# A change to a kernel

A Trainium2 kernel in Tile. Each change is traced through the code before it is run; then its result is given, and at the end why.

## The reference

~~~python
import numpy as np
import jax
import jax.numpy as jnp
def _softmax(x, axis=-1):
    return jax.nn.softmax(x, axis=axis)
def _gelu(x):
    return jax.nn.gelu(x, approximate=True)
def _silu(x):
    return jax.nn.silu(x)
def _sigmoid(x):
    return jax.nn.sigmoid(x)
def _layernorm(x, axis=-1, eps=1e-5):
    m = jnp.mean(x, axis=axis, keepdims=True)
    v = jnp.var(x, axis=axis, keepdims=True)
    return (x - m) / jnp.sqrt(v + eps)
def _scatter_add(tgt, idx, src, axis=0):
    return tgt.at[idx].add(src)
def _segment_sum(src, seg, n):
    return jax.ops.segment_sum(src, seg, n)
kernel_name = 'mk_adj_resnorm_d1_adj_512_30ed13'
def setup_inputs(seed: int = 0):
    np.random.seed(seed)
    _w = jnp.asarray
    def _rec_inputs():
        import jax
        import jax.numpy as jnp
        _gk = jax.random.key(seed)
        x = -0.0002928 + 1 * jax.random.normal(jax.random.fold_in(_gk, 1), (4096, 512), jnp.float32)
        _w = (1.0 + jnp.arange(4096, dtype=jnp.float32)) ** -0.5
        _w = _w / _w.mean()
        _pij = jnp.clip(0.00390625 * _w[:, None] * _w[None, :], 0.0, 1.0)
        _a = jax.random.uniform(jax.random.fold_in(_gk, 2), (4096, 4096)) < _pij
        _a = jnp.logical_or(_a, jnp.eye(4096, dtype=bool))
        _af = _a.astype(jnp.float32)
        _af = _af * jax.random.uniform(jax.random.fold_in(_gk, 3), (4096, 4096), jnp.float32, 0.05, 1e+09)
        adj = _af
        return x, adj
    x, adj = _rec_inputs()
    def _L0_gnn_setup():
        import jax, jax.numpy as jnp
        import numpy as np
        N_HEADS = 4
        N_HIDDEN = 512
        SLOPE = 0.01
        NEG = -1000000000.0
        key = jax.random.key(seed)
        k1, k2, k3, k4 = jax.random.split(key, 4)
        N, F_IN = (8192, 512)
        h = jax.random.normal(k1, (N, F_IN), dtype=jnp.float32)
        W = jax.random.normal(k2, (F_IN, N_HIDDEN * N_HEADS), dtype=jnp.float32) * 0.05
        a = jax.random.normal(k3, (N_HEADS, 2 * N_HIDDEN, 1), dtype=jnp.float32) * 0.05
        adj_mat = jnp.where(jax.random.uniform(k4, (N, N)) < 0.01, 0.0, NEG).astype(jnp.float32)
        return {'h': h, 'adj_mat': adj_mat, 'W': W, 'a': a}
    _L0_gnn_all = _L0_gnn_setup()
    _L0_gnn_in = {k: v for k, v in _L0_gnn_all.items() if k in ('W', 'a', )}
    del _L0_gnn_all
    return {
        "x": x,
        "adj": adj,
        "L0_gnn_W": _L0_gnn_in["W"],
        "L0_gnn_a": _L0_gnn_in["a"],
    }
def reference(x, adj, L0_gnn_W, L0_gnn_a):
    import jax
    import jax.numpy as jnp
    def _L0_gnn_ref(h, adj_mat, W, a):
        import jax, jax.numpy as jnp
        import numpy as np
        N_HEADS = 4
        N_HIDDEN = 512
        SLOPE = 0.01
        NEG = -1000000000.0
        N = h.shape[0]
        ht = (h @ W).reshape(N, N_HEADS, N_HIDDEN).transpose(1, 0, 2)
        a_src = a[:, :N_HIDDEN, 0]
        a_dst = a[:, N_HIDDEN:, 0]
        src = jnp.einsum('hnd,hd->hn', ht, a_src)
        dst = jnp.einsum('hnd,hd->hn', ht, a_dst)
        e = jax.nn.leaky_relu(src[:, :, None] + dst[:, None, :], SLOPE) + adj_mat[None]
        att = jax.nn.softmax(e, axis=-1)
        h_prime = jnp.einsum('hij,hjd->hid', att, ht)
        return h_prime.mean(axis=0)
    x = _layernorm(x + _L0_gnn_ref(x, adj, L0_gnn_W, L0_gnn_a), axis=-1)
    return x
~~~

## The kernel

This version passes the check below.

~~~python
from contextlib import ExitStack
import concourse.bass as bass
import concourse.tile as tile
from concourse import mybir
from concourse.bass import ds, ts
from concourse.masks import make_identity
from concourse._compat import with_exitstack
F32 = mybir.dt.float32
BF16 = mybir.dt.bfloat16
U32 = mybir.dt.uint32
I32 = mybir.dt.int32
AF = mybir.ActivationFunctionType
OP = mybir.AluOpType
AX = mybir.AxisListType
SLOPE = 0.01
EPS = 1e-5
LOWEST = -3.4028234663852886e38
HINTED = tuple(getattr(mybir.EngineType, name) for name in ("PE", "Activation", "DVE", "Pool"))
P = 128
C = 512
E = 32
E_EARLY = 16
E_LAST = 64
EARLY = 18
LAST = 4
SKIP = 8192
TABLED = range(1, 21)
@with_exitstack
def gat_resnorm_kernel(
    ctx: ExitStack,
    tc: tile.TileContext,
    x: bass.AP,
    adj: bass.AP,
    W: bass.AP,
    a: bass.AP,
    out: bass.AP,
):
    nc = tc.nc
    N, D = x.shape
    H = a.shape[0]
    KB = D // P
    NB = N // P
    ctx.enter_context(tc.manual_schedule())
    keep = ctx.enter_context(tc.tile_pool(name="keep", bufs=1))
    ident = keep.tile([P, P], F32, name="ident")
    n_bad = keep.tile([1, NB], I32, name="n_bad")
    any_bad = keep.tile([1, 1], I32, name="any_bad")
    leading_rows(tc, x, adj, W, a, out, ident, n_bad, any_bad)
    flag = nc.values_load(any_bad[0:1, 0:1], min_val=0, max_val=N)
    with tc.If(flag > 0, preferred_fallthrough_block=True, label="general"):
        general(tc, x, adj, W, a, out, ident, n_bad)
@with_exitstack
def leading_rows(ctx, tc, x, adj, W, a, out, ident, n_bad, any_bad):
    nc = tc.nc
    N, D = x.shape
    H = a.shape[0]
    KB, NB = D // P, N // P
    RB = NB - 1
    AHEAD = 5
    Q = 4
    PIECES = 4
    LATE = NB - Q
    BEHIND = LATE - Q
    landing = ctx.enter_context(tc.tile_pool(name="landing", bufs=1))
    landing.tile([P, 56], F32, name="pad")
    hold = landing.tile([P, NB, D], F32, name="hold")
    a_rows = landing.tile([2 * H, D], F32, name="a_rows")
    adj_pool = ctx.enter_context(tc.tile_pool(name="adj_pool", bufs=AHEAD + 1))
    y_pool = ctx.enter_context(tc.tile_pool(name="y_pool", bufs=6))
    lead_pool = ctx.enter_context(tc.tile_pool(name="lead_pool", bufs=1))
    LEADS = (8, 8, LAST)
    once = ctx.enter_context(tc.tile_pool(name="once", bufs=1))
    small = ctx.enter_context(tc.tile_pool(name="small", bufs=5))
    rows = ctx.enter_context(tc.tile_pool(name="rows", bufs=2))
    psum = ctx.enter_context(tc.tile_pool(name="psum", bufs=5, space=bass.MemoryType.PSUM))
    adj_rows = adj[P:, :].rearrange("(p nb) m -> nb p m", nb=RB)
    spans = ((E_EARLY, 0, EARLY), (E, EARLY, NB - LAST), (E_LAST, NB - LAST, NB))
    adj_segs = {e: adj.rearrange("n (s e) -> (n s) e", e=e) for e, _, _ in spans}
    x_rows = x[P:, :].rearrange("(p nb) d -> p nb d", nb=RB)
    out_rows = out[P:, :].rearrange("(p nb) d -> p nb d", nb=RB)
    w_blocks = W.rearrange("(p kb) (h d) -> p (kb h) d", p=P, h=H)
    w_at = NB - KB * H
    w_sum = once.tile([P, KB, D], F32, name="w_sum")
    adj_t = {}
    def pieces(ib):
        return PIECES if ib == NB - 1 else 2 if ib >= LATE else 1
    def load_adj(ib):
        if 0 <= ib < NB:
            t = adj_t[ib] = adj_pool.tile([P, N], F32, name="adj_t")
            n = pieces(ib)
            for k in range(n):
                rows_of = adj_rows[ib - 1] if ib else adj[:P, :]
                nc.sync.dma_start(t[:, ts(k, N // n)], rows_of[:, ts(k, N // n)])
    def load_x(lo, n):
        if lo == 0:
            nc.sync.dma_start(hold[:, 0, :], x[:P, :])
            lo, n = 1, n - 1
        if n:
            nc.sync.dma_start(hold[:, ds(lo, n), :], x_rows[:, ds(lo - 1, n), :])
    def load_w(kb, n):
        nc.sync.dma_start(hold[:, ds(w_at + kb * H, n * H), :], w_blocks[:, ds(kb * H, n * H), :])
    load_adj(0)
    for s in range(2):
        for h in range(0, H, H // 2):
            nc.scalar.dma_start(
                a_rows[ds(s * H + h, H // 2), :], a[ds(h, H // 2), ts(s, D), :].rearrange("h d o -> h (d o)")
            )
    for kb in range(0, KB, 2):
        load_w(kb, 2)
        load_adj(kb // 2 + 1)
    load_x(0, 1)
    for ib in range(KB // 2 + 1, AHEAD):
        load_adj(ib)
    load_x(1, Q - 1)
    make_identity(nc, ident)
    first = once.tile([P, NB], U32, name="first")
    for e, lo, hi in spans:
        if lo == 0:
            nc.gpsimd.iota(first[:, 0:1], pattern=[[0, 1]], base=0, channel_multiplier=N // e)
            lo = 1
        nc.gpsimd.iota(
            first[:, lo:hi], pattern=[[N // e, hi - lo]], base=(P + lo - 1) * N // e,
            channel_multiplier=RB * N // e,
        )
    ones = once.tile([P, P], F32, name="ones")
    nc.gpsimd.memset(ones, 1.0)
    width = once.tile([P, len(spans)], U32, name="width")
    for k, (e, _, _) in enumerate(spans):
        nc.gpsimd.iota(width[:, k : k + 1], pattern=[[0, 1]], base=e, channel_multiplier=0)
    power = once.tile([P, 4], F32, name="power")
    nc.gpsimd.memset(power, -0.5)
    eps = once.tile([P, 1], F32, name="eps")
    nc.gpsimd.memset(eps, EPS)
    zero = once.tile([P, 1], F32, name="zero")
    nc.gpsimd.memset(zero, 0.0)
    nth = once.tile([P, 1], I32, name="nth")
    nc.gpsimd.iota(nth, pattern=[[0, 1]], base=-1, channel_multiplier=-1)
    minus = once.tile([P, 1], F32, name="minus")
    nc.gpsimd.tensor_copy(minus, nth)
    ident_b = once.tile([P, P], BF16, name="ident_b")
    nc.gpsimd.tensor_copy(ident_b, ident)
    minus_b = once.tile([P, P], BF16, name="minus_b")
    nc.gpsimd.tensor_scalar(minus_b, ident, -1.0, None, op0=OP.mult)
    top = once.tile([P, NB, 8], F32, name="top")
    inner = once.tile([P, NB, 8], F32, name="inner")
    xx = once.tile([P, NB], F32, name="xx")
    nm = once.tile([P, NB], F32, name="nm")
    sd = once.tile([P, NB], F32, name="sd")
    lead_by = once.tile([P, 1], F32, name="lead_by")
    def span_of(ib):
        return next(k for k, (_, lo, hi) in enumerate(spans) if lo <= ib < hi)
    seg_of, at_of, lead_of, y_t, yt_of, o_ps = {}, {}, {}, {}, {}, {}
    low_of, pick_of = {}, {}
    def segment_maxima(ib, lo, hi):
        e = spans[span_of(ib)][0]
        if lo == 0:
            seg_of[ib] = small.tile([P, N // e], F32, name=f"seg{e}", bufs=2)
        n = max(pieces(ib), 2)
        for k in range(lo * n // PIECES, hi * n // PIECES):
            nc.vector.tensor_reduce(
                seg_of[ib][:, ts(k, N // e // n)],
                adj_t[ib][:, ts(k, N // n)].rearrange("p (s e) -> p s e", e=e), axis=AX.X, op=OP.max,
            )
    def find_segment(ib):
        seg = seg_of.pop(ib)
        nc.vector.max(out=top[:, ib, :], in_=seg)
        at = at_of[ib] = small.tile([P, 8], U32, name="at")
        nc.vector.max_index(at, top[:, ib, :], seg)
        if ib < NB - 1:
            fetch_segment(ib)
    def fetch_segment(ib):
        at = at_of.pop(ib)
        row = small.tile([P, 1], U32, name="row")
        nc.gpsimd.tensor_tensor(row, at[:, 0:1], first[:, ib : ib + 1], op=OP.add)
        k = span_of(ib)
        e = spans[k][0]
        lead = lead_pool.tile([P, e], F32, name=f"lead{e}", bufs=LEADS[k])
        nc.gpsimd.indirect_dma_start(
            out=lead, out_offset=None, in_=adj_segs[e],
            in_offset=bass.IndirectOffsetOnAxis(ap=row[:, :1], axis=0),
        )
        lead_of[ib] = lead
        if ib < NB - 1:
            start = at_of[ib] = small.tile([P, 1], U32, name="start")
            if ib in TABLED:
                away = small.tile([P, 1], F32, name="away")
                nc.gpsimd.tensor_scalar(away, at[:, 0:1], float(P // e), float(SKIP), op0=OP.is_lt, op1=OP.mult)
                nc.gpsimd.tensor_scalar(start, at[:, 0:1], float(e), away, op0=OP.mult, op1=OP.add)
            else:
                nc.gpsimd.tensor_tensor(start, at[:, 0:1], width[:, k : k + 1], op=OP.mult)
    def clear_rows(ib):
        y = y_t[ib] = y_pool.tile([P, D], F32, name="y")
        nc.scalar.copy(y, zero.to_broadcast([P, D]))
    def gather_rows(ib, col):
        if ib not in TABLED:
            y = y_t[ib] = y_pool.tile([P, D], F32, name="y")
            nc.gpsimd.indirect_dma_start(
                out=y, out_offset=None, in_=x,
                in_offset=bass.IndirectOffsetOnAxis(ap=col[:, :1], axis=0),
            )
            return
        nc.gpsimd.indirect_dma_start(
            out=y_t[ib], out_offset=None, in_=x,
            in_offset=bass.IndirectOffsetOnAxis(ap=col[:, :1], axis=0),
            bounds_check=N - 1, oob_is_err=False,
        )
        low = low_of[ib] = small.tile([P, 1], BF16, name="low")
        nc.gpsimd.tensor_scalar(low, col, float(SKIP - 1), float(SKIP - 1), op0=OP.max, op1=OP.subtract)
    def find_inner(ib):
        nc.vector.max(out=inner[:, ib, :], in_=lead_of[ib])
    def find_column(ib):
        if ib < BEHIND:
            find_inner(ib)
        within = small.tile([P, 8], U32, name="within")
        nc.vector.max_index(within, top[:, ib, :], lead_of[ib])
        col = small.tile([P, 1], U32, name="col")
        nc.gpsimd.tensor_tensor(col, at_of.pop(ib), within[:, 0:1], op=OP.add)
        gather_rows(ib, col)
    def find_column_in_row(ib):
        col = small.tile([P, 8], U32, name="col")
        nc.vector.max_index(col, top[:, ib, :], adj_t[ib])
        gather_rows(ib, col)
    def turned_rows(y):
        tp = psum.tile([P, KB, P], F32, name="tp", bufs=2)
        for kb in range(KB):
            nc.tensor.transpose(tp[:, kb, :], y[:, ds(kb, P, KB)], ident)
        yt = rows.tile([P, KB, P], F32, name="yt")
        nc.scalar.copy(yt, tp)
        return yt
    def turn(ib):
        yt_of[ib] = turned_rows(y_t.pop(ib))
    def residual(ib):
        start = ib not in o_ps
        if start:
            o_ps[ib] = psum.tile([P, D], F32, name="o")
        nc.tensor.matmul(o_ps[ib], ident, hold[:, ib, :], start=start, stop=False)
    def products(ib, lo=0, hi=KB):
        start = ib not in o_ps
        if start:
            o_ps[ib] = psum.tile([P, D], F32, name="o")
        for kb in range(lo, hi):
            nc.tensor.matmul(
                o_ps[ib], yt_of[ib][:, kb, :], w_sum[:, kb, :],
                start=(start and kb == 0), stop=(kb == KB - 1),
            )
    z = [once.tile([P, D], BF16, name=f"z{k}") for k in range(3)]
    of_table = {}
    def fill_table():
        yt = turned_rows(hold[:, 0, :])
        o = psum.tile([P, D], F32, name="o")
        for kb in range(KB):
            nc.tensor.matmul(o, yt[:, kb, :], w_sum[:, kb, :], start=(kb == 0), stop=(kb == KB - 1))
        whole = of_table[0] = rows.tile([P, D], F32, name="sq")
        nc.scalar.copy(whole, o)
        nc.scalar.copy(z[0], o)
    def split_table():
        for k in range(1, 3):
            o = psum.tile([P, D], F32, name="o")
            nc.tensor.matmul(o, ident, of_table[0], start=True, stop=False)
            for part in range(k):
                nc.tensor.matmul(o, minus_b, z[part], start=False, stop=(part == k - 1))
            nc.scalar.copy(z[k], o)
    def spread(ib):
        where = psum.tile([P, P], F32, name="px", bufs=1)
        nc.tensor.matmul(where, low_of.pop(ib).to_broadcast([P, P]), ident_b, start=True, stop=True)
        off = rows.tile([P, P], F32, name="off")
        nc.scalar.activation(off, where, AF.Square, bias=minus)
        pick = pick_of[ib] = rows.tile([P, P], BF16, name="pick")
        nc.scalar.activation(pick, off, AF.Relu, bias=1.0, scale=-1.0)
    def from_table(ib):
        start = ib not in o_ps
        if start:
            o_ps[ib] = psum.tile([P, D], F32, name="o")
        pick = pick_of.pop(ib)
        for k in range(3):
            nc.tensor.matmul(o_ps[ib], pick, z[k], start=(start and k == 0), stop=False)
    def row_norm(ib):
        sq = rows.tile([P, D], F32, name="sq")
        nc.scalar.activation(sq, hold[:, ib, :], AF.Square, accum_out=xx[:, ib : ib + 1])
    def put_by(ib):
        if ib == BEHIND:
            o_ps["by"] = adj_pool.tile([P, N // D, D], F32, name="adj_t")
        nc.scalar.copy(o_ps["by"][:, ib - BEHIND, :], o_ps.pop(ib))
    def add_x(engine, ib):
        o = o_ps[ib] = o_ps["by"][:, ib - BEHIND, :]
        engine.tensor_add(o, o, hold[:, ib, :])
    def stats(ib):
        o, i = o_ps[ib], slice(ib, ib + 1)
        sq = rows.tile([P, D], F32, name="sq")
        nc.scalar.activation(sq, o, AF.Identity, scale=-1.0 / D, accum_out=nm[:, i])
        sq = rows.tile([P, D], F32, name="sq")
        nc.scalar.activation(sq, o, AF.Square, bias=nm[:, i], accum_out=sd[:, i])
    def parked_stats(ib):
        o, i = o_ps.pop(ib), slice(ib, ib + 1)
        nc.scalar.activation(hold[:, ib, :], o, AF.Identity, scale=-1.0 / D, accum_out=nm[:, i])
        sq = rows.tile([P, D], F32, name="sq")
        nc.scalar.activation(sq, hold[:, ib, :], AF.Square, bias=nm[:, i], scale=-float(D), accum_out=sd[:, i])
    def rstd(i):
        nc.gpsimd.tensor_scalar(sd[:, i], sd[:, i], 1.0 / D, EPS, op0=OP.mult, op1=OP.add)
        nc.gpsimd.tensor_tensor(sd[:, i], sd[:, i], power[:, : i.stop - i.start], op=OP.pow)
        nc.gpsimd.tensor_mul(nm[:, i], nm[:, i], sd[:, i])
        if i.stop <= BEHIND:
            nc.gpsimd.tensor_scalar(sd[:, i], sd[:, i], -float(D), None, op0=OP.mult)
    def finish(ib):
        i = slice(ib, ib + 1)
        o = hold[:, ib, :] if ib < BEHIND else o_ps.pop(ib)
        nc.scalar.activation(hold[:, ib, :], o, AF.Identity, bias=nm[:, i], scale=sd[:, i])
    def residual_in_halves(ib):
        o_ps[ib] = [psum.tile([P, D // 2], F32, name="o") for _ in range(2)]
        for k, o in enumerate(o_ps[ib]):
            nc.tensor.matmul(o, ident, hold[:, ib, ts(k, D // 2)], start=True, stop=False)
    def products_of_half(ib, k):
        for kb in range(KB):
            nc.tensor.matmul(
                o_ps[ib][k], yt_of[ib][:, kb, :], w_sum[:, kb, ts(k, D // 2)],
                start=False, stop=(kb == KB - 1),
            )
    mean_var, rt = {}, {}
    def moments(ib):
        if ib < NB - 1:
            st = small.tile([P, nc.vector.BN_STATS_DIM], F32, name="st", bufs=2)
            nc.vector.bn_stats(st, o_ps[ib])
        else:
            st = halves_st
        mv = mean_var[ib] = small.tile([P, nc.vector.BN_AGGR_DIM], F32, name="mv", bufs=3)
        nc.vector.bn_aggr(mv, st)
        r = rt[ib] = sd[:, ib : ib + 1]
        nc.scalar.activation(r, mv[:, 1:2], AF.Sqrt, bias=eps)
    def factor(ib, shift=False):
        nc.vector.reciprocal(rt[ib], rt[ib])
        if shift:
            nc.vector.scalar_tensor_tensor(
                nm[:, ib : ib + 1], mean_var[ib][:, 0:1], -1.0, rt[ib], op0=OP.mult, op1=OP.mult
            )
    def normalise(ib, o, columns=slice(0, D)):
        nc.vector.tensor_scalar(
            hold[:, ib, columns], o, mean_var[ib][:, 0:1], rt[ib], op0=OP.subtract, op1=OP.mult
        )
    halves_st = once.tile([P, 2, nc.vector.BN_STATS_DIM], F32, name="halves_st")
    def stats_of_half(ib, k):
        nc.vector.bn_stats(halves_st[:, k, :], o_ps[ib][k])
    def finish_in_halves(ib):
        halves, i = o_ps.pop(ib), slice(ib, ib + 1)
        normalise(ib, halves[0], slice(0, D // 2))
        nc.scalar.activation(hold[:, ib, D // 2 :], halves[1], AF.Identity, bias=nm[:, i], scale=sd[:, i])
    def store(queue, lo, n):
        if lo == 0:
            queue.dma_start(out[:P, :], hold[:, 0, :])
            lo, n = 1, n - 1
        queue.dma_start(out_rows[:, ds(lo - 1, n), :], hold[:, ds(lo, n), :])
    def mean_of_heads(kb):
        o = psum.tile([P, D], F32, name="o")
        for h in range(H):
            nc.tensor.matmul(o, ident, hold[:, w_at + kb * H + h, :], start=(h == 0), stop=(h == H - 1))
        nc.scalar.activation(w_sum[:, kb, :], o, AF.Copy, scale=1.0 / H)
    vn = once.tile([P, 1], F32, name="vn")
    ww = once.tile([P, KB * H], F32, name="ww")
    aa = once.tile([2 * H, 1], F32, name="aa")
    def square_sum_of_w(k):
        sq = rows.tile([P, D], F32, name="sq")
        nc.scalar.activation(sq, hold[:, w_at + k, :], AF.Square, accum_out=ww[:, k : k + 1])
    def square_sums_of_a():
        sq = rows.tile([P, D], F32, name="sq")
        nc.scalar.activation(sq[: 2 * H, :], a_rows, AF.Square, accum_out=aa)
    n2 = once.tile([P, 2 * H], F32, name="n2")
    of_norms = {}
    def head_norms(part):
        if part == 0:
            each = once.tile([2 * H, 2 * H], F32, name="each")
            nc.vector.tensor_scalar_mul(each, ident[: 2 * H, : 2 * H], aa)
            pw = of_norms[0] = psum.tile([P, KB * H + 2 * H], F32, name="px", bufs=1)
            nc.tensor.matmul(pw[:, : KB * H], ones, ww, start=True, stop=True)
            nc.tensor.matmul(pw[:, KB * H :], ones[: 2 * H, :], each, start=True, stop=True)
        elif part == 1:
            pw = of_norms[0]
            w2 = once.tile([P, H], F32, name="w2")
            nc.vector.tensor_reduce(
                w2, pw[:, : KB * H].rearrange("p (k h) -> p h k", h=H), axis=AX.X, op=OP.add
            )
            for s in range(2):
                nc.vector.tensor_mul(n2[:, ts(s, H)], pw[:, ds(KB * H + s * H, H)], w2)
            nc.scalar.activation(n2, n2, AF.Sqrt)
        else:
            both = once.tile([P, H], F32, name="both")
            nc.vector.tensor_add(both, n2[:, :H], n2[:, H:])
            nc.vector.tensor_reduce(vn, both, axis=AX.X, op=OP.max)
    xg = once.tile([1, 1], F32, name="xg")
    of_bound = {}
    def bound(part):
        if part == 0:
            xm = once.tile([P, 1], F32, name="xm")
            nc.vector.tensor_reduce(xm, xx, axis=AX.X, op=OP.max)
            px = of_bound[0] = psum.tile([1, P], F32, name="px", bufs=1)
            nc.tensor.transpose(px, xm, ident)
        elif part == 1:
            nc.vector.tensor_reduce(xg, of_bound[0], axis=AX.X, op=OP.max)
        elif part == 2:
            pb = of_bound[2] = psum.tile([P, 1], F32, name="px", bufs=1)
            nc.tensor.matmul(pb, ones[0:1, :], xg, start=True, stop=True)
        else:
            nc.vector.tensor_mul(lead_by, of_bound[2], vn)
            nc.vector.tensor_scalar(lead_by, lead_by, 1.05, 110.0, op0=OP.mult, op1=OP.add)
    gap = once.tile([P, NB], F32, name="gap")
    def test():
        a1 = top[:, :, 0]
        nc.vector.tensor_tensor(gap, top[:, :, 1], inner[:, :, 1], op=OP.max)
        size = once.tile([P, NB], F32, name="size")
        nc.vector.scalar_tensor_tensor(size, a1, -1.0, a1, op0=OP.mult, op1=OP.max)
        nc.vector.tensor_sub(gap, a1, gap)
        nc.vector.tensor_scalar(size, size, -(2.0 ** -22), lead_by, op0=OP.mult, op1=OP.subtract)
        nc.vector.scalar_tensor_tensor(gap, gap, 0.9999, size, op0=OP.mult, op1=OP.add)
        nc.vector.tensor_scalar(gap, gap, 0.0, None, op0=OP.is_gt)
    def count():
        pg = psum.tile([1, NB], F32, name="px", bufs=1)
        nc.tensor.matmul(pg, ones[:, 0:1], gap, start=True, stop=True)
        return pg
    def report(pg):
        nc.vector.tensor_scalar(n_bad, pg, -1.0, float(P), op0=OP.mult, op1=OP.add)
        total = once.tile([1, 1], F32, name="total")
        nc.vector.tensor_reduce(total, pg, axis=AX.X, op=OP.add)
        nc.vector.tensor_scalar(any_bad, total, -1.0, float(N), op0=OP.mult, op1=OP.add)
    x_at = {lo - 1 - lo // (5 * Q): (lo, Q) for lo in range(Q, BEHIND, Q)}
    squares = list(range(KB * H))
    squares_at = {t: 2 if t < 7 else 1 for t in range(3, 15)}
    COLUMN, PROJECT, STATS, FINISH = 2, 3, 4, 8
    END = (*range(1, 3), *range(5, 20))
    for t in range(NB):
        if t == NB // 2:
            tc.mark_branch_hint_location("general", engines=HINTED)
        if t in x_at:
            load_x(*x_at[t])
        if t + AHEAD == NB - 1:
            load_x(LATE, Q)
        load_adj(t + AHEAD)
        middle = 1 if t == NB - 1 else 2
        segment_maxima(t, 0, middle)
        if t >= COLUMN and t not in END and t != COLUMN + 1:
            find_column(t - COLUMN)
        segment_maxima(t, middle, PIECES)
        if t == NB - 1:
            for ib in (BEHIND, BEHIND + 2):
                load_x(ib, 2)
        find_segment(t)
        if t in END:
            find_column(t - 1 if t <= COLUMN else t - COLUMN)
        if t + 1 in TABLED:
            clear_rows(t + 1)
        if t >= FINISH and t % Q == 0:
            rstd(slice(t - FINISH, t - FINISH + Q))
        if t < 2:
            mean_of_heads(t)
        elif t == 2:
            mean_of_heads(2)
            mean_of_heads(3)
            fill_table()
        if t == 0:
            square_sums_of_a()
        if t in (24, 26, 28):
            head_norms((t - 24) // 2)
        ib = t - PROJECT
        if t == NB - 1:
            for late in range(LATE, NB):
                row_norm(late)
        if t == NB - 2:
            residual(LATE)
            residual(LATE + 1)
        if ib >= 0:
            if ib in TABLED:
                spread(ib)
            turn(ib)
            if ib > BEHIND:
                products(ib - 1, KB - 1, KB)
            if ib < BEHIND:
                residual(ib)
            if ib in TABLED:
                from_table(ib)
            products(ib, 0, KB if ib < BEHIND else KB - 1)
            if ib == 0:
                split_table()
        for _ in range(squares_at.get(t, 0)):
            square_sum_of_w(squares.pop(0))
        if t >= BEHIND + STATS:
            put_by(t - STATS)
        elif t >= STATS:
            row_norm(t - STATS)
            parked_stats(t - STATS)
        if t > FINISH:
            finish(t - FINISH - 1)
    finish(BEHIND - 1)
    for ib in range(BEHIND, LATE):
        row_norm(ib)
    nc.scalar.activation(xx, xx, AF.Sqrt)
    for ib in range(0, 2 * Q, Q):
        store(nc.sync, ib, Q)
    for ib in range(2 * Q, 4 * Q, 2):
        store(nc.sync, ib, 2)
    for ib in range(4 * Q, BEHIND, Q):
        store(nc.sync, ib, Q)
    add_x(nc.gpsimd, BEHIND)
    find_column(NB - 2)
    fetch_segment(NB - 1)
    add_x(nc.gpsimd, BEHIND + 1)
    find_column_in_row(NB - 1)
    add_x(nc.gpsimd, BEHIND + 2)
    products(LATE, KB - 1, KB)
    turn(NB - 3)
    residual_in_halves(NB - 1)
    products(NB - 3, 0, 1)
    stats(BEHIND)
    bound(0)
    moments(LATE)
    bound(1)
    products(NB - 3, 1, KB - 1)
    bound(2)
    stats(BEHIND + 1)
    factor(LATE)
    normalise(LATE, o_ps.pop(LATE))
    for ib in range(BEHIND, NB):
        find_inner(ib)
    bound(3)
    test()
    turn(NB - 2)
    stats(BEHIND + 2)
    rstd(slice(BEHIND, BEHIND + 3))
    products(NB - 3, KB - 1, KB)
    pg = count()
    products(NB - 2, 0, KB - 1)
    report(pg)
    moments(NB - 3)
    factor(NB - 3)
    normalise(NB - 3, o_ps.pop(NB - 3))
    turn(NB - 1)
    products(NB - 2, KB - 1, KB)
    add_x(nc.vector, LATE - 1)
    finish(BEHIND)
    finish(BEHIND + 1)
    moments(LATE - 1)
    finish(BEHIND + 2)
    products_of_half(NB - 1, 0)
    products_of_half(NB - 1, 1)
    nc.vector.tensor_add(hold[:, NB - 2, :], o_ps[NB - 2], hold[:, NB - 2, :])
    o_ps[NB - 2] = hold[:, NB - 2, :]
    moments(NB - 2)
    factor(LATE - 1, shift=True)
    finish(LATE - 1)
    stats_of_half(NB - 1, 0)
    factor(NB - 2)
    normalise(NB - 2, o_ps.pop(NB - 2))
    stats_of_half(NB - 1, 1)
    moments(NB - 1)
    factor(NB - 1, shift=True)
    finish_in_halves(NB - 1)
    for ib, n in ((LATE, 2), (BEHIND, 2), (BEHIND + 2, 2), (NB - 2, 1)):
        store(nc.sync, ib, n)
    store(nc.sync, NB - 1, 1)
@with_exitstack
def general(ctx, tc, x, adj, W, a, out, ident, n_bad):
    nc = tc.nc
    N, D = x.shape
    KB, NB, NCH, Q = D // P, N // P, N // C, C // P
    RB = NB - 1
    H = a.shape[0]
    const = ctx.enter_context(tc.tile_pool(name="const", bufs=1))
    x_sb = const.tile([P, NB, D], F32, name="x_sb")
    dst_b = const.tile([P, H, N], F32, name="dst_b")
    src = const.tile([P, NB, H], F32, name="src")
    w_sb = const.tile([P, KB, H * D], F32, name="w_sb")
    x_blocks = x.rearrange("(nb p) d -> p nb d", p=P)
    w_blocks = W.rearrange("(kb p) m -> p kb m", p=P)
    with ExitStack() as pre:
        alone = pre.enter_context(tc.tile_pool(name="all", bufs=1))
        sd_all = alone.tile([2 * H, N], F32, name="sd_all")
        v = alone.tile([P, KB, 2 * H], F32, name="v")
        a_rows = alone.tile([2 * H, D], F32, name="a_rows_g")
        at_d = alone.tile([P, KB, 2 * H], F32, name="at_d")
        two = pre.enter_context(tc.tile_pool(name="two", bufs=2))
        pps = pre.enter_context(tc.tile_pool(name="pps", bufs=2, space=bass.MemoryType.PSUM))
        for g in range(NCH):
            nc.gpsimd.dma_start(x_sb[:, ts(g, Q), :], x_blocks[:, ts(g, Q), :])
        for kb in range(KB):
            nc.gpsimd.dma_start(w_sb[:, kb, :], w_blocks[:, kb, :])
        for s in range(2):
            nc.gpsimd.dma_start(a_rows[ts(s, H), :], a[:, ts(s, D), :].rearrange("h d o -> h (d o)"))
        ps = pps.tile([P, KB, P], F32, name="ps_x")
        for k in range(KB):
            nc.tensor.transpose(ps[:, k, : 2 * H], a_rows[:, ts(k, P)], ident[: 2 * H, : 2 * H])
        nc.scalar.copy(at_d, ps[:, :, : 2 * H])
        for kb in range(KB):
            for h in range(H):
                ps = pps.tile([P, KB, P], F32, name="ps_x")
                for k in range(KB):
                    nc.tensor.transpose(ps[:, k, :], w_sb[:, kb, ds(h * D + k * P, P)], ident)
                wt = two.tile([P, KB, P], F32, name="wt")
                nc.scalar.copy(wt, ps)
                pv = pps.tile([P, 2], F32, name="ps_s")
                for k in range(KB):
                    nc.tensor.matmul(
                        pv, wt[:, k, :], at_d[:, k, h : 2 * H : H], start=(k == 0), stop=(k == KB - 1)
                    )
                nc.vector.tensor_copy(v[:, kb, h : 2 * H : H], pv)
        for g in range(NCH):
            xT = two.tile([P, KB, C], F32, name="xT")
            for q in range(Q):
                ps = pps.tile([P, KB, P], F32, name="ps_x")
                for kb in range(KB):
                    nc.tensor.transpose(ps[:, kb, :], x_sb[:, g * Q + q, ts(kb, P)], ident)
                nc.scalar.copy(xT[:, :, ts(q, P)], ps)
            ps = pps.tile([2 * H, C], F32, name="ps_sd")
            for kb in range(KB):
                nc.tensor.matmul(ps, v[:, kb, :], xT[:, kb, :], start=(kb == 0), stop=(kb == KB - 1))
            sd = sd_all[:, ts(g, C)]
            nc.vector.tensor_copy(sd, ps)
            for h in range(H):
                pb = pps.tile([P, C], F32, name="ps_b")
                one_hot = ident[: 2 * H, H + h : H + h + 1].to_broadcast([2 * H, P])
                nc.tensor.matmul(pb, one_hot, sd, start=True, stop=True)
                nc.vector.tensor_copy(dst_b[:, h, ts(g, C)], pb)
        for ib in range(NB):
            pt = pps.tile([P, 2 * H], F32, name="ps_s")
            rows_of = sd_all[:, ds(P + ib - 1, P, RB)] if ib else sd_all[:, :P]
            nc.tensor.transpose(pt, rows_of, ident[: 2 * H, : 2 * H])
            nc.vector.tensor_copy(src[:, ib, :], pt[:, :H])
    score = ctx.enter_context(tc.tile_pool(name="score", bufs=1))
    turned = ctx.enter_context(tc.tile_pool(name="turned", bufs=2))
    stat = ctx.enter_context(tc.tile_pool(name="stat", bufs=2))
    psum = ctx.enter_context(tc.tile_pool(name="psum_g", bufs=2, space=bass.MemoryType.PSUM))
    def block(src_of, adj_of, x_of, out_of):
        src_i = stat.tile([P, H], F32, name="src_i", bufs=1)
        nc.vector.tensor_copy(src_i, src_of.rearrange("p o h -> p (o h)"))
        held = psum.tile([P, D], F32, name="o_ps", bufs=1)
        adj_t = score.tile([P, N], F32, name="adj_g")
        nc.gpsimd.dma_start(adj_t, adj_of)
        for h in range(H):
            s = score.tile([P, N], F32, name="s")
            nc.scalar.activation(s, dst_b[:, h, :], AF.Identity, bias=src_i[:, h : h + 1])
            nc.vector.scalar_tensor_tensor(s, s, SLOPE, s, op0=OP.mult, op1=OP.max)
            m = stat.tile([P, 1], F32, name="m")
            nc.vector.tensor_tensor_reduce(
                out=s, in0=s, in1=adj_t, scale=1.0, scalar=LOWEST, op0=OP.add, op1=OP.max, accum_out=m
            )
            nc.vector.tensor_scalar_mul(m, m, -1.0)
            z = stat.tile([P, 1], F32, name="z")
            nc.scalar.activation(s, s, AF.Exp, bias=m, accum_out=z)
            y_ps = psum.tile([P, D], F32, name="y_ps")
            for c in range(NCH):
                ps = psum.tile([P, Q, P], F32, name="pt_ps")
                for q in range(Q):
                    nc.tensor.transpose(ps[:, q, :], s[:, ds(c * C + q * P, P)], ident)
                pt = turned.tile([P, Q, P], F32, name="pt")
                (nc.scalar.copy if c % 2 else nc.vector.tensor_copy)(pt, ps)
                for q in range(Q):
                    nc.tensor.matmul(
                        y_ps, pt[:, q, :], x_sb[:, c * Q + q, :],
                        start=(c == 0 and q == 0), stop=(c == NCH - 1 and q == Q - 1),
                    )
            nc.vector.tensor_scalar_mul(z, z, float(H))
            nc.vector.reciprocal(z, z)
            y = turned.tile([P, D], F32, name="y_g")
            nc.vector.tensor_scalar_mul(y, y_ps, z)
            ps = psum.tile([P, Q, P], F32, name="pt_ps")
            for q in range(Q):
                nc.tensor.transpose(ps[:, q, :], y[:, ts(q, P)], ident)
            yt = turned.tile([P, KB, P], F32, name="pt")
            nc.scalar.copy(yt, ps)
            for kb in range(KB):
                nc.tensor.matmul(
                    held, yt[:, kb, :], w_sb[:, kb, ts(h, D)],
                    start=(h == 0 and kb == 0), stop=(h == H - 1 and kb == KB - 1),
                )
        r = turned.tile([P, D], F32, name="y_g")
        nc.gpsimd.dma_start(r, x_of)
        nc.vector.tensor_add(r, r, held)
        st = stat.tile([P, nc.vector.BN_STATS_DIM], F32, name="st_g")
        nc.vector.bn_stats(st, r)
        mv = stat.tile([P, nc.vector.BN_AGGR_DIM], F32, name="mv_g")
        nc.vector.bn_aggr(mv, st)
        sd = stat.tile([P, 1], F32, name="sd_g")
        nc.vector.tensor_scalar_add(sd, mv[:, 1:2], EPS)
        nc.scalar.activation(sd, sd, AF.Sqrt)
        nc.vector.reciprocal(sd, sd)
        nc.vector.tensor_scalar(r, r, mv[:, 0:1], sd, op0=OP.subtract, op1=OP.mult)
        nc.gpsimd.dma_start(out_of, r)
    here = nc.values_load(n_bad[0:1, 0:1], min_val=0, max_val=P)
    with tc.If(here > 0):
        block(src[:, 0:1, :], adj[:P, :], x[:P, :], out[:P, :])
    with tc.For_i(0, RB, 1) as ib:
        of_block = stat.tile([1, 1], I32, name="of_block", bufs=1)
        nc.vector.tensor_copy(of_block, n_bad[:, 1:][0:1, ds(ib, 1)])
        here = nc.values_load(of_block[0:1, 0:1], min_val=0, max_val=P)
        with tc.If(here > 0):
            rows_of = ds(ib, P, RB)
            block(src[:, 1:, :][:, ds(ib, 1), :], adj[P:, :][rows_of, :], x[P:, :][rows_of, :], out[P:, :][rows_of, :])
_INS = ['x', 'adj', 'L0_gnn_W', 'L0_gnn_a']
_OUTS = [((4096, 512), 'float32')]
def kernel(**inputs):
    import numpy as _np
    import concourse.bacc as _bacc
    import concourse.tile as _tile
    from concourse import mybir as _mybir
    from concourse.bass_utils import run_bass_kernel_spmd as _run
    nc = _bacc.Bacc("TRN2", target_bir_lowering=False, num_devices=1)
    arrays, args = {}, []
    for name in _INS:
        a = _np.ascontiguousarray(inputs[name])
        arrays[f"in_{name}_dram"] = a
        args.append(nc.dram_tensor(f"in_{name}_dram", a.shape, _mybir.dt.from_np(a.dtype), kind="ExternalInput").ap())
    for i, (shape, dtype) in enumerate(_OUTS):
        dt = _mybir.dt.from_np(_np.dtype(dtype))
        args.append(nc.dram_tensor(f"out_{i}_dram", shape, dt, kind="ExternalOutput").ap())
    with _tile.TileContext(nc) as tc:
        gat_resnorm_kernel(tc, *args)
    r = _run(nc, [arrays], core_ids=[0])
    got = tuple(r.results[0][f"out_{i}_dram"] for i in range(len(_OUTS)))
    return got[0]
~~~

## The check

Each version is built for the chip and then run in the instruction-level simulator with its race detector on. The run must end, and the outputs must be finite and agree with the reference within bounds. A version can fail by a data race, a semaphore race, a deadlock, NaN or inf, wrong values, a read of memory that it has not written, or a refusal by the build. The simulator fills memory that was never written with NaN and refuses most reads of bytes that still belong to an earlier tile. Tile gives a tile its slot at its first write; tiles of one tag take their slots in the order in which the code first writes them, while other ready work may be reordered; a deadlock over slots is found when the kernel is built.

## Change 1, to the kernel above

~~~diff
--- before.py
+++ after.py
@@ -127,8 +127,6 @@
     width = once.tile([P, len(spans)], U32, name="width")
     for k, (e, _, _) in enumerate(spans):
         nc.gpsimd.iota(width[:, k : k + 1], pattern=[[0, 1]], base=e, channel_multiplier=0)
-    power = once.tile([P, 4], F32, name="power")
-    nc.gpsimd.memset(power, -0.5)
     eps = once.tile([P, 1], F32, name="eps")
     nc.gpsimd.memset(eps, EPS)
     zero = once.tile([P, 1], F32, name="zero")
@@ -155,7 +153,7 @@
         e = spans[span_of(ib)][0]
         if lo == 0:
             seg_of[ib] = small.tile([P, N // e], F32, name=f"seg{e}", bufs=2)
-        n = max(pieces(ib), 2)
+        n = max(pieces(ib), 1 if ib in END else 2)
         for k in range(lo * n // PIECES, hi * n // PIECES):
             nc.vector.tensor_reduce(
                 seg_of[ib][:, ts(k, N // e // n)],
@@ -295,9 +293,10 @@
         nc.scalar.activation(hold[:, ib, :], o, AF.Identity, scale=-1.0 / D, accum_out=nm[:, i])
         sq = rows.tile([P, D], F32, name="sq")
         nc.scalar.activation(sq, hold[:, ib, :], AF.Square, bias=nm[:, i], scale=-float(D), accum_out=sd[:, i])
+    def root(i):
+        nc.scalar.activation(sd[:, i], sd[:, i], AF.Sqrt, bias=eps, scale=1.0 / D)
     def rstd(i):
-        nc.gpsimd.tensor_scalar(sd[:, i], sd[:, i], 1.0 / D, EPS, op0=OP.mult, op1=OP.add)
-        nc.gpsimd.tensor_tensor(sd[:, i], sd[:, i], power[:, : i.stop - i.start], op=OP.pow)
+        nc.vector.reciprocal(sd[:, i], sd[:, i])
         nc.gpsimd.tensor_mul(nm[:, i], nm[:, i], sd[:, i])
         if i.stop <= BEHIND:
             nc.gpsimd.tensor_scalar(sd[:, i], sd[:, i], -float(D), None, op0=OP.mult)
@@ -423,7 +422,7 @@
     squares = list(range(KB * H))
     squares_at = {t: 2 if t < 7 else 1 for t in range(3, 15)}
     COLUMN, PROJECT, STATS, FINISH = 2, 3, 4, 8
-    END = (*range(1, 3), *range(5, 20))
+    END = (*range(1, 3), *range(5, 28))
     for t in range(NB):
         if t == NB // 2:
             tc.mark_branch_hint_location("general", engines=HINTED)
@@ -432,11 +431,12 @@
         if t + AHEAD == NB - 1:
             load_x(LATE, Q)
         load_adj(t + AHEAD)
-        middle = 1 if t == NB - 1 else 2
+        middle = PIECES if t in END else 1 if t == NB - 1 else 2
         segment_maxima(t, 0, middle)
         if t >= COLUMN and t not in END and t != COLUMN + 1:
             find_column(t - COLUMN)
-        segment_maxima(t, middle, PIECES)
+        if t not in END:
+            segment_maxima(t, middle, PIECES)
         if t == NB - 1:
             for ib in (BEHIND, BEHIND + 2):
                 load_x(ib, 2)
@@ -455,8 +455,8 @@
             fill_table()
         if t == 0:
             square_sums_of_a()
-        if t in (24, 26, 28):
-            head_norms((t - 24) // 2)
+        if 21 <= t < 24:
+            head_norms(t - 21)
         ib = t - PROJECT
         if t == NB - 1:
             for late in range(LATE, NB):
@@ -484,6 +484,8 @@
         elif t >= STATS:
             row_norm(t - STATS)
             parked_stats(t - STATS)
+        if FINISH <= t + 1 < NB and (t + 1) % Q == 0:
+            root(slice(t + 1 - FINISH, t + 1 - FINISH + Q))
         if t > FINISH:
             finish(t - FINISH - 1)
     finish(BEHIND - 1)
@@ -521,6 +523,7 @@
     test()
     turn(NB - 2)
     stats(BEHIND + 2)
+    root(slice(BEHIND, BEHIND + 3))
     rstd(slice(BEHIND, BEHIND + 3))
     products(NB - 3, KB - 1, KB)
     pg = count()
~~~

### Trace

1. The hunks in order, with N=4096, D=512, KB=4, NB=32, Q=4, LATE=28, BEHIND=24.
 - `power` and its memset go.
 - `segment_maxima`: `n` becomes 1 for blocks in `END` with one piece; touches `seg{e}` and `adj_t`.
 - new `root(i)`, a ScalarE Sqrt on `sd[:, i]` with `bias=eps`; `rstd` loses the affine and pow and gains `nc.vector.reciprocal`.
 - `END` grows from 5..19 to 5..27.
 - `middle = PIECES` for `END`; the second `segment_maxima` is skipped there.
 - `head_norms` moves from t=24, 26, 28 to t=21, 22, 23; touches the `px` PSUM tag (`bufs=1`).
 - `root` is called in the loop one step before `rstd`, and once in the tail.

2. Removed name: does any line still read `power`? Its only reader was the deleted `op=OP.pow` line. `general` has its own names. Nothing remains.

3. Reduction pieces. For t=1, `pieces(1)=1`, `n=1`, lo=0, hi=4: `range(0, 1)`, so one reduce of `adj_t[:, ts(0,4096)]` viewed as [128, 256, 16] into `seg[:, ts(0,256)]`. At t=20, e=32: [128, 128, 32] into 128 columns. At t=27 the same shape. For t=0, 3, 4, `n=2`, `middle=2`: ranges (0,1) and (1,2). For t=28 to 30, pieces=2 gives the same pair. For t=31, n=4: (0,1) and (1,4). Every segment column is written before `nc.vector.max`. `END` is bound before the loop calls the closure. A hi of 2 with n=1 would leave `seg` unwritten, but `middle` is 4 exactly for `t in END`. Closed by `middle = PIECES if t in END`.

4. Does each block still get one `find_column`? t=1 gives 0, t=2 gives 1, t=3 is excluded, t=4 gives 2, t=5..27 give 3..25 through the late call, and t=28..31 give 26..29 through the early call. The tail gives 30, and 31 uses `find_column_in_row`. No gap or repeat.

5. At t=20..27 `find_column(t-2)` now follows `find_segment(t)`. Are slots enough? `start`, `at`, `row`, `col`, `within` have 5 slots, with at most three blocks outstanding. `lead32` has 8 slots for blocks 18..27; at t=27 blocks 24 to 27 must survive for the later `find_inner`, and block 26 takes slot 18's place, long finished. `y_t[20]` is cleared at t=19, before its gather at t=22. `y` order is still 19, 20, 21, 22. Closed.

6. Timing of `root`. STATS is 4, so `parked_stats(0..3)` run at t=4..7. At t=7, `(t+1)%4==0`, and `root(slice(0,4))` follows `parked_stats(3)` in the same pass. `rstd(slice(0,4))` is at t=8, `finish(0)` at t=9. Middle: t=15 roots 8..11, read by `rstd` at t=16. Last: t=27, `parked_stats(23)` then `root(slice(20,24))`, then `rstd` at t=28. At t=31, `t+1 < NB` fails and no `rstd` wants it. In the tail, `root(slice(24,27))` follows `stats(BEHIND+2)` and precedes `rstd`. Every rstd has its root, and no column is rooted twice: columns 27 to 31 get theirs from `moments`.

7. Arithmetic. `sd` holds the sum of squared deviations; `sqrt(sd/512 + eps)` then a reciprocal equals the former power of -0.5. The parked columns still get the factor -512. Values are positive because eps is added, so no NaN. `eps` is written by `nc.gpsimd.memset(eps, EPS)` before the loop. The operands are fp32 SBUF, legal as a [P,1] bias; the Trainium skill warns off `Rsqrt` and `Reciprocal` on ScalarE and recommends a Sqrt and VectorE's reciprocal, the pair used here.

8. Engine crossing: ScalarE writes `sd`, VectorE reciprocates in place, GpSimd multiplies, ScalarE reads in `finish`. All are tile accesses, so dependencies are drawn. Could the new VectorE wait close a cycle? At t=8 it waits for ScalarE work of t=7, which waits for PE work on block 3 and older. In the tail it waits for `stats(26)`, which needs `add_x(nc.gpsimd, 26)` and `turn(NB-2)` earlier on ScalarE; that needs `find_column(NB-2)`, issued on VectorE before the reciprocal. No cycle.

9. `head_norms` inputs. `ww` is filled by 8 calls at t=3..6 and 8 at t=7..14, all 16 columns. `aa` is written at t=0. `vn` is read first in `bound(3)`. All in time.

10. The `px` slot. `spread(ib)` runs for ib=1..20, that is t=4..23, and allocates `where` in `px` with one slot. At t=21 `head_norms(0)` writes `pw` in `px`; the same pass then calls `spread(18)`, whose matmul wants the slot, while the readers of `pw` are in `head_norms(1)` at t=22. The old times 24, 26, 28 lay after the last spread. Does this cross into a cycle? PE waits at `where` for block 18 until VectorE has done the t=22 `tensor_reduce` and two multiplies.

11. What VectorE needs to get there: `segment_maxima(22)` needs `load_adj(22)`, issued at t=17 into the slot of block 16; `find_segment(22)`; then `find_column(20)`, needing block 20's `lead` and `start` from GpSimd. GpSimd at t=21..22 gathers into `y_t[19]` and `y_t[20]`, both cleared by ScalarE by t=19; `y(20)` reuses the slot of `y(14)`, turned at t=17. `low(20)` reuses the slot of `low(15)`, read at t=18. No `rstd` falls at t=21 or 22. So nothing on VectorE's path depends on PE's `spread(18)` or on ScalarE's `off` behind it. The dependence graph is acyclic with each engine in its written order: PE stalls about one pass, then resumes.

12. Does anything else collide in `px`? `spread(19)` at t=22 follows `head_norms(1)`, and `spread(20)` at t=23 follows `head_norms(2)`, which takes no PSUM. `bound` comes later. Only one crossing exists. `tc.manual_schedule()` has no printed body; were it to fix one total order over all engines, the slot would never be freed and the build would report a deadlock. Under the stated rule that other ready work may proceed, it is freed.

13. Weighing. Reductions, columns, roots and arithmetic close on their lines. The riskiest new access is the write of `where` for block 18 into the single `px` slot while `pw` awaits its readers; it closes because `head_norms(1)` on VectorE at t=22 needs nothing from that matmul. The forecast is a pass, with a slot deadlock at build as the one serious alternative.

Verdict before the run: it passes the check (chance of passing: 62 in 100).

### Result

The version passed the check. It also gave the right result on a Trainium2 chip.

## Why change 1 passed

A near version read memory that it had not written, or went out of bounds:

~~~text
RuntimeError: Attempt to read data for sbuf tensor sd_140 (id: 30) accessed memory that's uninitialized
~~~

From that version to this one:

~~~diff
--- before.py
+++ after.py
@@ -485,5 +485,5 @@
             row_norm(t - STATS)
             parked_stats(t - STATS)
-        if t + 1 >= FINISH and (t + 1) % Q == 0:
+        if FINISH <= t + 1 < NB and (t + 1) % Q == 0:
             root(slice(t + 1 - FINISH, t + 1 - FINISH + Q))
         if t > FINISH:
~~~

The place that could most easily have broken is the last trip of the new `root` call. With `FINISH`=8, `NB`=32 and `Q`=4, the test `t + 1 >= FINISH and (t + 1) % Q == 0` also holds at t=31 and selects `root(slice(24, 28))`. From t=28 on, the branch `t >= BEHIND + STATS` runs `put_by`, not `parked_stats`, so columns 24 to 27 of `sd` have no `accum_out` yet. `stats(BEHIND)` to `stats(BEHIND + 2)` and `moments(LATE - 1)` fill them only in the tail. The Sqrt would therefore read bytes never written. That is what the near version's message says: `sbuf tensor sd_140` holds memory that is uninitialized.

The line `if FINISH <= t + 1 < NB and (t + 1) % Q == 0:` ends the calls at t=27. There `root(slice(20, 24))` follows `parked_stats(23)` in the same pass. Columns 24 to 26 get their root from `root(slice(BEHIND, BEHIND + 3))` after `stats(BEHIND + 2)`, and column 27 from `moments`.

The deciding rule, that reading memory never written is refused, comes from the check and the message. The columns follow from the code. The kernel before the change had no `root`; its `rstd` ran on columns 24 to 26 only in the tail.

The trace in hindsight. The forecast was right. Step 6 decided it: it traced `root` at t=7, 15 and 27 and saw the guard fail at t=31. It gave as the reason only that no `rstd` wants the value, not that columns 24 to 27 are still unwritten. Step 8 is false in "waits for PE work on block 3 and older": the t=7 ScalarE work includes `turn(4)`, so block 4's transposes too; no cycle follows. Step 12 rested on the left-out body of `tc.manual_schedule()`. The pass settles that doubt: the single `px` slot crossing at t=21 and 22 neither stops the build nor hangs. "about one pass" in step 11 is a guess, not run.

To carry over. When a per-group step is moved one trip ahead of its consumer inside a loop, check the last trip: the modulus test may select a group whose columns are written only after the loop.
